# A change to a kernel

A Trainium2 kernel in Tile. Each change is traced through the code before it is run; then its result is given, and at the end why.

## The inputs

From the reference program:

~~~python
kernel_name = 'mk_sandwich_d1_jaxref_r4_36db59'
~~~

The reference program's inputs, by name, type and shape:

~~~text
L0_attn_x: float32 [8, 512, 512]
L0_attn_W_dkv: float32 [512, 128]
L0_attn_b_dkv: float32 [128]
L0_attn_W_dq: float32 [512, 128]
L0_attn_b_dq: float32 [128]
L0_attn_W_uk: float32 [128, 0]
L0_attn_b_uk: float32 [0]
L0_attn_W_uv: float32 [128, 512]
L0_attn_b_uv: float32 [512]
L0_attn_W_uq: float32 [128, 0]
L0_attn_b_uq: float32 [0]
L0_attn_W_qr: float32 [128, 512]
L0_attn_b_qr: float32 [512]
L0_attn_W_kr: float32 [512, 512]
L0_attn_b_kr: float32 [512]
L0_attn_W_o: float32 [512, 512]
L0_attn_b_o: float32 [512]
L0_ffn_SU_ug: float32 [512]
L0_ffn_SU_dp: float32 [2048]
L0_ffn_Wscale_ug: float32 [4096]
L0_ffn_Wscale_dp: float32 [512]
L0_ffn_W_up: float32 [2048, 512]
L0_ffn_W_gate: float32 [2048, 512]
L0_ffn_W_down: float32 [512, 2048]
~~~

## The kernel

This version passes the check below. Parts that the changes do not touch are left out, as marked.

~~~python
import math
from contextlib import ExitStack
import concourse.bass as bass
import concourse.tile as tile
from concourse import mybir
from concourse.bass import ds, ts
from concourse.masks import make_identity
from concourse._compat import with_exitstack
F32 = mybir.dt.float32
BF16 = mybir.dt.bfloat16
I32 = mybir.dt.int32
AF = mybir.ActivationFunctionType
ALU = mybir.AluOpType
AX = mybir.AxisListType
P = 128
NB, S, D = 8, 512, 512
DH, GH = 32, 4
NK = D // P
NT = S // P
INTER = 2048
NI = INTER // P
EPS = 1e-5
QSCALE = 1.0 / math.sqrt(DH)
C_BDKV, C_BDQ, C_BKR, C_BQR = 0, 1, 2, 6
C_SU, C_SUDP, C_WSU, C_WSG, C_BUV, C_END = 10, 14, 30, 46, 62, 66
# ... lines 26 to 45 left out
):
    nc = tc.nc
    PSUM = bass.MemoryType.PSUM
    const = ctx.enter_context(tc.tile_pool(name="const", bufs=1))
    stat = ctx.enter_context(tc.tile_pool(name="stat", bufs=12))
    dram = ctx.enter_context(tc.tile_pool(name="x1", bufs=1, space=bass.MemoryType.DRAM))
    x1d = [dram.tile([S, D], F32, name=f"x1d{b}", tag=f"x1d{b}") for b in range(NB)]
    ident = const.tile([P, P], F32, name="ident")
    make_identity(nc, ident)
    nhalf = const.tile([P, NT], F32, name="nhalf")
    nc.vector.memset(nhalf, -0.5)
    pv = const.tile([P, C_END], F32, name="pv")
    nc.gpsimd.dma_start(out=pv, in_=pvec)
    h128 = const.tile([P, P], F32, name="h128")
    wsdp_bc = const.tile([P, D], F32, name="wsdp_bc")
    su = const.tile([P, NK, 1], F32, name="su")
    wsu = const.tile([P, NI], F32, name="wsu")
    bqs = const.tile([P, NK], F32, name="bqs")
    def scales():
        nc.vector.tensor_scalar_mul(bqs, pv[:, C_BQR : C_BQR + NK], QSCALE)
        nc.vector.tensor_scalar_mul(su[:, :, 0], pv[:, C_SU : C_SU + NK], 1.0 / math.sqrt(D))
        nc.vector.tensor_mul(wsu, pv[:, C_WSU : C_WSU + NI], pv[:, C_SUDP : C_SUDP + NI])
        nc.vector.tensor_scalar_mul(wsu, wsu, 1.0 / math.sqrt(INTER))
    eps = const.tile([P, NT], F32, name="eps")
    nc.vector.memset(eps, EPS)
    qkv = ctx.enter_context(tc.tile_pool(name="a_qkv", bufs=2))
    xpool = ctx.enter_context(tc.tile_pool(name="a_x", bufs=1))
    xt_p = ctx.enter_context(tc.tile_pool(name="a_xt", bufs=2))
    def bn(dst, src, name):
        st = stat.tile([P, 6], F32, tag="st", name=f"st_{name}")
        nc.vector.bn_stats(out=st, in_=src)
        nc.vector.bn_aggr(out=dst, in_=st)
    def inverse_std(mv, n, name):
        rs = stat.tile([P, NT], F32, tag="rs", name=f"rs_{name}")
        nc.gpsimd.tensor_add(rs[:, :n], mv[:, :n, 1], eps[:, :n])
        nc.gpsimd.tensor_tensor(rs[:, :n], rs[:, :n], nhalf[:, :n], ALU.pow)
        return rs
    def shift_of(mv, rs, n, name):
        sh = stat.tile([P, NT], F32, tag="sh", name=f"sh_{name}")
        nc.vector.scalar_tensor_tensor(
            sh[:, :n], mv[:, :n, 0], -1.0, rs[:, :n], ALU.mult, ALU.mult
        )
        return sh
    NP = NB // 2
    NH = NI // 2
    units = [(p, i, w) for p in range(NP) for i in range(NH) for w in "gu"]
    A11, A12, S3, A22, S1, S2, S4 = range(7)
    wsrc = {"g": w_gateT, "u": w_upT}
    wsd, wt = {}, {}
    wdd = dram.tile([P, NI * D], F32, name="wdd", tag="wdd")
    def load_unit(p, i, what):
        u = units.index((p, i, what))
        pool, tag = (xpool, "x") if u % 3 == 0 else (xt_p, "xT")
        t = pool.tile([P, NT, D], F32, tag=tag, name=f"w_{p}_{i}_{what}")
        w = t.rearrange("p t d -> p (t d)").rearrange("p (s k m) -> p s k m", k=2, m=P)
        wt[p, i, what] = w
        if p > 0:
            nc.sync.dma_start(
                out=w[:, 0:7].rearrange("p s k m -> p (s k m)"), in_=wsd[i, "raw" if what == "u" and not deep_pair(p, i) else what]
            )
            return
        for h in range(2):
            nc.sync.dma_start(
# ... lines 109 to 111 left out
    def combine(i, what):
        w = wt[0, i, what]
        nc.gpsimd.tensor_add(w[:, S1], w[:, S3], w[:, A22])
        nc.gpsimd.tensor_sub(w[:, S3], w[:, A11], w[:, S3])
        nc.gpsimd.tensor_sub(w[:, S2], w[:, S1], w[:, A11])
        nc.gpsimd.tensor_sub(w[:, S4], w[:, A12], w[:, S2])
    def deep_pair(p, i):
        return p > 1 or p == 1 and i > 0
    def keep_unit(i, what):
        w = wt[0, i, what][:, 0:7]
        name = "raw" if what == "u" and not deep_pair(1, i) else what
        if name != "u" or name == "raw":
            wsd[i, name] = dram.tile(
                [P, 7 * 2 * P], F32, name=f"wsd_{i}_{name}", tag=f"wsd{i}{name}"
            )
            nc.sync.dma_start(out=wsd[i, name], in_=w.rearrange("p s k m -> p (s k m)"))
        if what == "g":
            return
        wsd[i, "u"] = dram.tile([P, 7 * 2 * P], F32, name=f"wsd_{i}_u", tag=f"wsd{i}u")
        d = wsd[i, "u"].rearrange("p (s k m) -> p s k m", k=2, m=P)
        nc.sync.dma_start(out=d[:, 1:6:2], in_=w[:, 1:6:2])
        nc.sync.dma_start(out=d[:, 0:7:2, 1], in_=w[:, 0:7:2, 1])
        nc.sync.dma_start(out=d[:, 0:7:2, 0], in_=s3[i])
# ... lines 135 to 137 left out
    def in_load(j):
        b, t = rows[j]
        xrow[j] = room["xin"](f"xin_{b}_{t}")
        nc.sync.dma_start(out=xrow[j], in_=x1d[b][ts(t, P), :])
    def in_stats(j):
        mv = stat.tile([P, NT, 2], F32, tag="mvf", name=f"mvf_{j}")
        bn(mv[:, 0, :], xrow[j], f"f{j}")
        xrow[j] = xrow[j], mv, inverse_std(mv, 1, f"f{j}")
    def in_shift(j):
        xr_, mv, rs = xrow[j]
        xrow[j] = xr_, rs, shift_of(mv, rs, 1, f"f{j}")
    def in_norm(j):
        xr_, rs, sh = xrow[j]
        nc.scalar.activation(xr_, xr_, AF.Identity, bias=sh[:, 0:1], scale=rs[:, 0:1])
        xrow[j] = xr_
    def in_step(j, had, n):
        if had:
            in_had(j)
            if j + 2 < n:
                in_shift(j + 2)
            return
        in_flip(j)
        if j + 3 < n:
            in_load(j + 3)
        if j + 1 < n:
            in_norm(j + 1)
        if j + 2 < n:
            in_stats(j + 2)
    def in_flip(j):
        ps = room["bank"](f"fxt_{j}").rearrange("p (k q) -> p k q", k=NK)
        for k in range(NK):
            nc.tensor.transpose(ps[:, k, :], xrow[j][:, ts(k, P)], ident)
        xflat[j] = room["flat"](f"xflat_{j}")
        nc.vector.tensor_mul(xflat[j], ps, su.to_broadcast([P, NK, P]))
    def in_had(j):
        b, t = rows[j]
        if t == 0:
            xb[b] = qkv.tile([P, NK, S], F32, tag=("kT", "qT")[b % 2], name=f"xb_{b}")
# ... lines 176 to 187 left out
    def operand(p, k):
        b11, b21 = xb[2 * p][:, 0:2], xb[2 * p][:, 2:4]
        b12, b22 = xb[2 * p + 1][:, 0:2], xb[2 * p + 1][:, 2:4]
        if k == 0:
            ops[p] = {"B11": b11, "B21": b21, "B22": b22}
        o = ops[p]
        if k < 2:
            o[f"home{k}"] = qkv.tile([P, NT, D], F32, tag="v", name=f"T{k + 1}_{p}")
        o[f"T{k + 1}"] = o[f"home{k % 2}"][:, 2 * (k // 2) : 2 * (k // 2) + 2]
        a, b = [(b12, b11), (b22, o.get("T1")), (b22, b12), (b21, o.get("T2"))][k]
        nc.vector.tensor_sub(o[f"T{k + 1}"], a, b)
    with ExitStack() as actx:
        wa = actx.enter_context(tc.tile_pool(name="wa", bufs=1))
        row = actx.enter_context(tc.tile_pool(name="a_row", bufs=4))
        cproj = actx.enter_context(tc.tile_pool(name="a_c", bufs=1))
        rp = actx.enter_context(tc.tile_pool(name="a_rope", bufs=3))
        pp = actx.enter_context(tc.tile_pool(name="a_p", bufs=1))
        fo = actx.enter_context(tc.tile_pool(name="a_fold", bufs=1))
        op = actx.enter_context(tc.tile_pool(name="a_o", bufs=2))
        sm = actx.enter_context(tc.tile_pool(name="a_sm", bufs=2))
        ps_s = actx.enter_context(tc.tile_pool(name="ps_s", bufs=3, space=PSUM))
        ps_o = actx.enter_context(tc.tile_pool(name="ps_o", bufs=1, space=PSUM))
        ps_f = actx.enter_context(tc.tile_pool(name="ps_f", bufs=1, space=PSUM))
        rdram = actx.enter_context(
            tc.tile_pool(name="rd", bufs=2, space=bass.MemoryType.DRAM)
# ... lines 213 to 215 left out
        def load_x(b, by=1):
            xs[b] = xpool.tile([P, NT, D], F32, tag="x", name=f"x{b}")
            xv = x[b].rearrange("(c p) d -> p c d", p=P)
            for c in range(0, NT, by):
                nc.sync.dma_start(out=xs[b][:, c : c + by, :], in_=xv[:, c : c + by, :])
        def load_row(b, t):
            if b < NB - 1:
                xr[b, t] = row.tile([P, D], F32, tag="xr", name=f"xr_{b}_{t}", bufs=2)
            else:
                xr[b, t] = fo.tile(
                    [P, D], F32, tag="wwza"[t], name=f"xr_{b}_{t}", bufs=2 - t // 2
                )
            nc.sync.dma_start(out=xr[b, t], in_=x[b, ts(t, P), :])
        load_x(0)
        wdkv_sb = wa.tile([P, NK, P], F32, name="wdkv_sb")
        wdq_sb = wa.tile([P, NK, P], F32, name="wdq_sb")
        wkr_sb = wa.tile([P, NK, D], F32, name="wkr_sb")
        wuv_sb = wa.tile([P, D], F32, name="wuv_sb")
        wqr_sb = wa.tile([P, D], F32, name="wqr_sb")
        wo_sb = wa.tile([P, NK, D], F32, name="wo_sb")
        cs = wa.tile([P, 2, S], F32, name="cs")
# ... lines 237 to 240 left out
        ident_b = wa.tile([P, P], BF16, name="ident_b")
        ones_b = wa.tile([P, P], BF16, name="ones_b")
        ones_f = wa.tile([P, DH], F32, name="ones_f")
        bo3 = wa.tile([P, D], BF16, name="bo3")
        parts = []
        for i in range(2):
            parts.append(wa.tile([P, NT, GH, DH], BF16, name=f"parts{i}"))
# ... lines 248 to 250 left out
        def bank(wide, name):
            if wide or end:
                return ps_s.tile([P, 2, S], F32, tag="s", name=name)[:, 0, :]
            return ps_f.tile([P, S], F32, tag="f", name=name)
        made, small = [], []
        def out_bias_in():
            lin = row.tile([P, S], F32, tag="y", name="bo_in")
            nc.sync.dma_start(out=lin, in_=b_o.partition_broadcast(P))
            rep = row.tile([P, S], F32, tag="y", name="buv_rep")
            repv = rep.rearrange("p (k q) -> p k q", k=NK)
            for k in range(NK):
                nc.vector.tensor_scalar(
                    repv[:, k, :], ident, 0.0, pv[:, C_BUV + k : C_BUV + k + 1], ALU.mult, ALU.add
                )
            made.append((lin, repv))
        def out_bias():
            lin, repv = made.pop()
            ps = bank(False, "ps_bo")
            for k in range(NK):
# ... lines 270 to 273 left out
            hi = row.tile([P, S], F32, tag="y", name="bo_hi")
            def upper_row():
                nc.vector.tensor_single_scalar(
                    hi.bitcast(I32), lin.bitcast(I32), -65536, op=ALU.bitwise_and
                )
            def keep(src, r):
                if r == 0:
                    nc.vector.tensor_scalar_mul(bo3, src, ident[:, 0:1])
                else:
                    nc.vector.scalar_tensor_tensor(
                        bo3, src, ident[:, r : r + 1], bo3, ALU.mult, ALU.add
                    )
            for r in range(2):
                small.append(upper_row)
                small.append(lambda r=r: keep(hi, r))
                small.append(lambda: nc.vector.tensor_sub(lin, lin, hi))
            small.append(lambda: keep(lin, 2))
        stats = {}
        def x_stats(b, t):
            if t == 0:
                stats[b] = stat.tile([P, NT, 2], F32, tag="mvx", name=f"mvx_{b}")
            bn(stats[b][:, t, :], xs[b][:, t, :], f"x{b}_{t}")
            if t == NT - 1:
                stats[b] = stats[b], inverse_std(stats[b], NT, f"x{b}")
        def x_shift(b):
            mv, rs = stats[b]
            stats[b] = rs, shift_of(mv, rs, NT, f"x{b}")
        def x_norm(b, t):
            rs, sh = stats[b]
            xn[b, t] = row.tile([P, D], F32, tag="xn", name=f"xn_{b}_{t}", bufs=3)
            nc.scalar.activation(
                xn[b, t], xs[b][:, t, :], AF.Identity, bias=sh[:, t : t + 1], scale=rs[:, t : t + 1]
            )
        def x_flip(b, t, wide=False):
            if t == 0:
                xT[b] = xt_p.tile([P, NK, S], F32, tag="xT", name=f"xT_{b}")
            ps = bank(wide, f"xt_{b}_{t}").rearrange("p (k q) -> p k q", k=NK)
            for k in range(NK):
                nc.tensor.transpose(ps[:, k, :], xn[b, t][:, ts(k, P)], ident)
            def leave():
                nc.scalar.copy(xT[b][:, :, ts(t, P)], ps)
            if wide:
                return leave
            leave()
        def compress(b, what, wide=False):
            w, col = {"ckv": (wdkv_sb, C_BDKV), "cq": (wdq_sb, C_BDQ)}[what]
            ps = bank(wide, f"ps_{what}_{b}")
            for k in range(NK):
                nc.tensor.matmul(
                    ps, lhsT=w[:, k, :], rhs=xT[b][:, k, :], start=(k == 0), stop=(k == NK - 1)
                )
            c = cproj.tile([P, S], F32, tag=what, name=f"{what}_{b}")
            nc.scalar.activation(c, ps, AF.Identity, bias=pv[:, col : col + 1])
            cT[b, what] = c
        def rotate(dst, ps, bias, scale, name, first=None, second=None):
            lin = rp.tile([P, S], F32, tag="lin", name=f"lin_{name}")
            nc.scalar.activation(lin, ps, AF.Identity, bias=bias, scale=scale)
            def rest():
                rot = rp.tile([P, S], F32, tag="rot", name=f"rot_{name}", bufs=2)
                nc.vector.stream_shuffle(rot, lin, swap)
                (first or nc.gpsimd).tensor_mul(lin, lin, cs[:, 0, :])
                (second or nc.gpsimd).tensor_mul(rot, rot, cs[:, 1, :])
                (first or nc.gpsimd).tensor_add(dst, lin, rot)
            turns.append(rest)
        turns = []
        def turn():
            while turns:
                turns.pop(0)()
        def key(b, g, wide=False):
            if g == 0:
                kT[b] = qkv.tile([P, NK, S], F32, tag="kT", name=f"kT_{b}")
# ... lines 345 to 353 left out
            rotate(
                kT[b][:, g, :], ps, pv[:, C_BKR + g : C_BKR + g + 1], 1.0, f"k{b}_{g}",
                None, nc.vector if wide and g and b == 0 else None,
            )
        def query(b, g, wide=False):
            if g == 0:
                qT[b] = qkv.tile([P, NK, S], F32, tag="qT", name=f"qT_{b}")
            ps = bank(wide, f"ps_q_{b}_{g}")
            nc.tensor.matmul(
                ps, lhsT=wqr_sb[:, ts(g, P)], rhs=cT[b, "cq"], start=True, stop=True
            )
            rotate(
                qT[b][:, g, :], ps, bqs[:, g : g + 1], QSCALE, f"q{b}_{g}",
                nc.vector if wide and b == g == 0 else None, nc.vector if wide and b == 0 else None,
            )
        def value(b, t, wide=False):
            if t == 0:
                vv[b] = qkv.tile([P, NT, D], F32, tag="v", name=f"v_{b}")
            ps = bank(wide, f"ps_v_{b}_{t}")
            nc.tensor.matmul(
                ps, lhsT=cT[b, "ckv"][:, ts(t, P)], rhs=wuv_sb, start=True, stop=True
            )
            nc.scalar.copy(vv[b][:, t, :], ps)
        NF = D // 16
        folds = []
        def fold_load(n):
            w = fo.tile([P, NI, NF], F32, tag="w", name=f"fw_{n}", bufs=2)
            nc.sync.dma_start(
                out=w, in_=w_downT[:, ts(n, NF)].rearrange("(c p) m -> p c m", p=P)
            )
            folds.append((n, w))
        def fold(n, wide=False):
# ... lines 386 to 388 left out
            z = fo.tile([P, NI, NF], F32, tag="z", name=f"fz_{n}")
            a = fo.tile([P, NI, NF], F32, tag="a", name=f"fa_{n}")
            nc.scalar.copy(z, ps)
            def level(src, dst, h):
                sv = src.rearrange("p (a t b) n -> p a t (b n)", t=2, b=h)
                dv = dst.rearrange("p (a t b) n -> p a t (b n)", t=2, b=h)
                nc.vector.tensor_add(dv[:, :, 0, :], sv[:, :, 0, :], sv[:, :, 1, :])
                nc.vector.tensor_sub(dv[:, :, 1, :], sv[:, :, 0, :], sv[:, :, 1, :])
            def keep():
                nc.sync.dma_start(
                    out=wdd.rearrange("p (c m) -> p c m", c=NI)[:, :, ts(n, NF)], in_=w
                )
            levels.extend(
                [
                    lambda: level(z, a, 1),
                    lambda: level(a, z, 2),
                    lambda: level(z, a, 4),
                    lambda: level(a, w, 8),
                    keep,
                ]
            )
        levels = []
        brow, nms, pt, o_ps, o_sb, rec = {}, {}, {}, {}, {}, {}
        NG = NB * NK
        def row_max(n, qc):
            b, g = divmod(n, NK)
            if qc == 0:
                nms[n] = sm.tile([P, NT, GH], F32, tag="nm", name=f"nm_{n}")
            sp = [
                ps_s.tile([P, 2, S], F32, tag="s", name=f"s_{n}_{qc}_{h}") for h in range(2)
# ... lines 419 to 432 left out
        def split(n):
            m, rest = parts[n % 2], nms[n]
            for i in range(2):
                nc.gpsimd.tensor_copy(m[:, :, :, i], rest)
                nc.gpsimd.tensor_sub(rest, rest, m[:, :, :, i])
            nc.gpsimd.tensor_copy(m[:, :, :, 2], rest)
        def bias_rows(n):
            ps = ps_f.tile([P, NT, P], BF16, tag="f", name=f"ps_b_{n}")
            for qc in range(NT):
                nc.tensor.transpose(
                    ps[:, qc, :], parts[n % 2][:, qc].rearrange("p j r -> p (j r)"), ident_b
                )
            brow[n] = sm.tile([P, NT, P], BF16, tag="brow", name=f"brow_{n}")
            nc.scalar.copy(brow[n], ps)
        def scores_t(n, c):
            b, g = divmod(n, NK)
            sp = [
                ps_s.tile([P, 2, S], F32, tag="s", name=f"t_{n}_{c}_{h}") for h in range(2)
# ... lines 451 to 469 left out
            def weight(h):
                pt[n, c, h] = pp.tile(
                    [P, 2, S], F32, tag=f"p{c % 2}{h}", name=f"p_{n}_{c}_{h}", bufs=3 - c % 2
                )
                nc.scalar.activation(pt[n, c, h], sp[h], AF.Exp)
            weight(0)
            return lambda: weight(1)
        def add_up(n, c):
            for j in range(GH):
                into = pt[n, c - 1, j // 2][:, j % 2, :]
                nc.gpsimd.tensor_add(into, into, pt[n, c, j // 2][:, j % 2, :])
        def add_pairs(n):
            for h in range(2):
                into = pt[n, 2, h]
                nc.vector.tensor_add(into, into, pt[n, 0, h])
        def weigh(n, c):
            b, g = divmod(n, NK)
            if c == 0:
                o_ps[n] = ps_o.tile([P, S], F32, tag="o", name=f"ops_{n}")
            for j in range(GH):
                nc.tensor.matmul(
                    o_ps[n][j * DH : (j + 1) * DH, :],
                    lhsT=vv[b][:, c, ds(g * P + j * DH, DH)],
                    rhs=pt[n, c, j // 2][:, j % 2, :],
                    start=(c == 0),
                    stop=(c == NT - 1),
                )
        def weighed(n):
            o_sb[n] = op.tile([P, S], F32, tag="osb", name=f"osb_{n}")
            nc.scalar.copy(o_sb[n], o_ps[n])
        def sums(n, parts=(2,)):
            ps = ps_f.tile([P, S], F32, tag="f", name=f"l_{n}")
# ... lines 502 to 510 left out
            rec[n] = op.tile([P, S], F32, tag="rec", name=f"rec_{n}")
            if n == NG - 1:
                nc.vector.reciprocal(rec[n], ps)
                return
            nc.scalar.copy(rec[n], ps)
            lc[n] = sm.tile([P, S // DH], F32, tag="lc", name=f"lc_{n}")
# ... lines 517 to 519 left out
        def invert(n):
            rc = sm.tile([P, S // DH], F32, tag="rc", name=f"rc_{n}")
            nc.vector.reciprocal(rc, lc[n])
            rd = rdram.tile([GH, S], F32, tag="rd", name=f"rd_{n}")
            nc.sync.dma_start(out=rd.rearrange("j (c e) -> (j c) e", c=DH), in_=rc)
            for j in range(GH):
                rows = slice(j * DH, (j + 1) * DH)
                nc.sync.dma_start(out=rec[n][rows, :], in_=rd[j].partition_broadcast(DH))
        lc, oT, ys = {}, {}, {}
        def divide(n):
            b, g = divmod(n, NK)
            if g == 0:
                oT[b] = op.tile([P, NK, S], F32, tag="oT", name=f"oT_{b}", bufs=1)
            nc.vector.tensor_mul(oT[b][:, g, :], o_sb[n], rec[n])
        def out_part(ps, b, qc, k):
            if k == 0:
                nc.tensor.matmul(ps, lhsT=ones_b, rhs=bo3, start=True, stop=False)
            nc.tensor.matmul(
                ps,
                lhsT=oT[b][:, k, ts(qc, P)],
                rhs=wo_sb[:, k, :],
                start=False,
                stop=(k == NK - 1),
            )
        def out_copy(ps, b, qc):
            ys[b, qc] = row.tile([P, D], F32, tag="y", name=f"y_{b}_{qc}")
            nc.scalar.copy(ys[b, qc], ps)
        def out_proj(b, qc):
            ps = bank(False, f"ps_y_{b}_{qc}")
            for k in range(NK):
                out_part(ps, b, qc, k)
            out_copy(ps, b, qc)
        def out_stats(b, qc):
            mv = stat.tile([P, NT, 2], F32, tag="mvy", name=f"mvy_{b}_{qc}")
            bn(mv[:, 0, :], ys[b, qc], f"y{b}_{qc}")
            ys[b, qc] = ys[b, qc], (mv, inverse_std(mv, 1, f"y{b}_{qc}"))
            if b < NB - 1:
                load_row(b, qc)
        def out_shift(b, qc):
            y, (mv, rs) = ys[b, qc]
            ys[b, qc] = y, rs, shift_of(mv, rs, 1, f"y{b}_{qc}")
        def residual(b, qc):
            y, rs, sh = ys.pop((b, qc))
            nc.scalar.activation(y, y, AF.Identity, bias=sh[:, 0:1], scale=rs[:, 0:1])
            nc.gpsimd.tensor_add(y, xr[b, qc], y)
            ys[b, qc] = y
        def store(b, qc):
            nc.sync.dma_start(out=x1d[b][ts(qc, P), :], in_=ys.pop((b, qc)))
        AHEAD = NT + 2
        awake = stat.tile([P, NT], F32, tag="sh", name="awake")
        nc.scalar.activation(awake, nhalf, AF.Exp)
        mv0, norm0 = [], []
        def first_shift(t):
            norm0[t] = norm0[t], shift_of(mv0[t], norm0[t], 1, f"x0_{t}")
        for t in range(NT):
            mv0.append(stat.tile([P, NT, 2], F32, tag="mvx", name=f"mvx_0_{t}"))
# ... lines 576 to 581 left out
        for t in range(NT):
            xn[0, t] = row.tile([P, D], F32, tag="xn", name=f"xn_0_{t}", bufs=3)
            rs, sh = norm0[t]
            nc.scalar.activation(
                xn[0, t], xs[0][:, t, :], AF.Identity, bias=sh[:, 0:1], scale=rs[:, 0:1]
            )
            if leaves:
# ... lines 589 to 632 left out
        BETWEEN = {
# ... lines 634 to 636 left out
        BEHIND = {
# ... lines 638 to 643 left out
        OUT = {7: 0, 8: 1, 9: 2, 10: 3}
        APART = {n: (0, 2) for n in range(NG - NK, NG - 2)}
        APART[NG - 2], APART[NG - 1] = (0, 2, 3), (0, 1, 2, 3)
        FOLDS = [4, 9, 14, 20, 26, 31] + [
            NK * NT * b + i for b in range(2, NB - 1) for i in (4, 10)
        ]
        READ = [0] + [g - 3 for g in FOLDS[1:]]
        TWO = (8, 9, 10, 12, 14, 15)
        def piece(table, b, i, wide=False):
            if b == 0 and table is BEHIND and i == 8:
                out_bias()
            if i in table:
                fn, d, what = table[i]
                if 0 <= b + d < NB:
                    fn(b + d, what, *([True] if wide else []))
            if NK * NT * b + i in FOLDS and (table is BETWEEN) == (i in TWO):
                fold(FOLDS.index(NK * NT * b + i), wide)
            if b == NB - 1 and (i, table is BEHIND) in ENTRY:
                in_step(*ENTRY[i, table is BEHIND], 2 * NT)
# ... lines 663 to 666 left out
        ENTRY = {place: divmod(s, 2) for s, place in enumerate(places)}
        room["xin"] = lambda name: row.tile([P, D], F32, tag="xn", name=name, bufs=3)
        room["flat"] = lambda name: rp.tile([P, S], F32, tag="lin", name=name).rearrange(
# ... lines 670 to 672 left out
        room["z"] = lambda name: rp.tile([P, S], F32, tag="rot", name=name, bufs=2).rearrange(
            "p (k q) -> p k q", k=NK
        )
        room["bank"] = lambda name: bank(False, name)
        def early(b, i):
            if b > 0 and i - 3 in OUT:
                residual(b - 1, OUT[i - 3])
            if b + 2 < NB and i in (12, 14, 15):
                x_norm(b + 2, max(i - 13, 0))
            if i == 0 and 0 < b + 1 < NB:
                x_norm(b + 1, 3)
        def later(b, i):
            if b > 0 and i - 1 in OUT:
                out_stats(b - 1, OUT[i - 1])
            if b > 0 and i - 2 in OUT:
                out_shift(b - 1, OUT[i - 2])
            if b > 0 and i - 5 in OUT:
                store(b - 1, OUT[i - 5])
            if b + 2 < NB:
                if i == 4:
                    load_x(b + 2, NT)
                elif 7 <= i < 11:
                    x_stats(b + 2, i - 7)
                elif i == 11:
                    x_shift(b + 2)
        for t in range(NG * NT):
# ... lines 699 to 703 left out
            ends_group = c == NT - 1 and n + 1 < NG
            if not ends_group:
                second()
            turn()
# ... lines 708 to 716 left out
            if ends_group:
                bias_rows(n + 1)
                second()
            if c == 1 and n < NG - 1 or c == 3 and n < NG - 2:
                add_up(n, c)
            if n > NG - NK:
                if c == 1:
                    sums(n - 1, APART[n - 1])
            elif c == 2 and n > 0:
                sums(n - 1)
            if not last_steps and (i not in TWO or b == NB - 1):
                piece(BETWEEN, b, i)
            if c == 0 and n > 0:
                weighed(n - 1)
            u = t + AHEAD
            if u < NG * NT:
                row_max(*divmod(u, NT))
                if u % NT == NT - 1:
                    split(u // NT)
            early(b, i)
            turn()
            if c == 0 and 0 < n <= NG - NK:
                add_pairs(n - 1)
            later(b, i)
            if b == 0 and i == 6:
                out_bias_in()
            if levels and i > 0:
                levels.pop(0)()
            if small:
                small.pop(0)()
            if t in READ:
                fold_load(READ.index(t))
            if b == NB - 2 and i == 12:
                for j in range(3):
                    in_load(j)
            elif b == NB - 2 and i == 13:
                in_stats(0)
                in_stats(1)
            elif b == NB - 2 and i == 14:
                in_shift(0)
                in_shift(1)
            elif b == NB - 2 and i == 15:
                in_norm(0)
            elif b == NB - 1 and 2 <= i < 5:
                load_unit(*units[i - 2])
            elif b == NB - 1 and 12 <= i:
                load_row(b, i - 12)
            elif b == NB - 1 and i == 8:
                combine(*units[0][1:])
            if i in TWO and b < NB - 1:
# ... lines 767 to 773 left out
        last = [
            ps_s.tile([P, 2, S], F32, tag="s", name=f"ps_y_{b}_{h}") for h in range(2)
        ]
        last = [last[qc // 2][:, qc % 2, :] for qc in range(NT)]
        while levels:
            levels.pop(0)()
        in_had(6)
        for k in range(NK):
            if k == 1:
                in_flip(7)
            elif k == 2:
                in_had(7)
                divide(NG - 2)
                sums(NG - 1, APART[NG - 1])
                divide(NG - 1)
            for qc in range(NT):
                out_part(last[qc], b, qc, k)
        for k in range(4):
            operand(0, k)
        for qc in range(NT):
            out_copy(last[qc], b, qc)
            out_stats(b, qc)
        for qc in range(NT):
            out_shift(b, qc)
        for qc in range(NT):
            y, rs, sh = ys.pop((b, qc))
            nc.vector.tensor_scalar(y, y, rs[:, 0:1], sh[:, 0:1], ALU.mult, ALU.add)
            nc.gpsimd.tensor_add(y, xr[b, qc], y)
            nc.gpsimd.dma_start(out=x1d[b][ts(qc, P), :], in_=y)
    fctx = ctx.enter_context(ExitStack())
    fctx.enter_context(tc.manual_schedule())
    fw = fctx.enter_context(tc.tile_pool(name="fw", bufs=1, reuse_waits="tile"))
    fs = fctx.enter_context(tc.tile_pool(name="fs", bufs=1, reuse_waits="tile"))
    ps_y = fctx.enter_context(tc.tile_pool(name="ps_y", bufs=1, space=PSUM, reuse_waits="tile"))
    ps_u = fctx.enter_context(tc.tile_pool(name="ps_u", bufs=4, space=PSUM, reuse_waits="tile"))
    def ubank(name):
        return ps_u.tile([P, S], F32, tag="u", name=name)
    room["xin"] = lambda name: fw.tile([P, D], F32, tag="xin", name=name, bufs=3)
    for j in range(2 * NT, 2 * NT + 3):
        in_load(j)
    HS = S // 2
    DEEP = {1: "B11", 5: "T1", 7: "T3", 3: "B22"}
    SLOT = {1: A11, 2: A12, 6: S2, 5: S1, 7: S3, 3: S4, 4: A22}
    OPERAND = {1: "B11", 2: "B21", 6: "T2", 5: "T1", 7: "T3", 3: "B22", 4: "T4"}
    tt, w2, w2d = {}, {}, {}
    def deep_operand(p, n):
        tt[p, n] = fs.tile([P, 3, HS], F32, tag=f"tt{n}", name=f"tt{n}_{p}")
        x_, t = ops[p][DEEP[n]], tt[p, n]
        nc.vector.tensor_sub(t[:, 0], x_[:, 0, HS:], x_[:, 0, :HS])
        nc.vector.tensor_sub(t[:, 1], x_[:, 1, HS:], t[:, 0])
        nc.vector.tensor_sub(t[:, 2], x_[:, 1, :HS], t[:, 1])
    def deep_last(p, n):
        x_ = ops[p][DEEP[n]]
        nc.vector.tensor_sub(x_[:, 0, HS:], x_[:, 1, HS:], x_[:, 0, HS:])
    def deep_weights(i):
        if i > 0:
            w2[i] = fs.tile([P, 3, 4, P], F32, tag="w2", name=f"w2_0_{i}")
            s3[i] = fs.tile([P, 4, P], F32, tag="h3", name=f"s3_{i}")
        wg, wu, t = wt[0, i, "g"], wt[0, i, "u"], w2[i]
        nc.vector.tensor_add(t[:, 0], wu[:, 0:8:2, 0], wu[:, 0:8:2, 1])
        nc.vector.tensor_sub(s3[i], wg[:, 0:8:2, 0], wu[:, 0:8:2, 0])
        nc.vector.tensor_sub(t[:, 1], t[:, 0], wg[:, 0:8:2, 0])
        nc.vector.tensor_sub(t[:, 2], wg[:, 0:8:2, 1], t[:, 1])
    def deep_keep(i):
        w2d[i] = dram.tile([P, 12 * P], F32, name=f"w2d_{i}", tag=f"w2d{i}")
        nc.sync.dma_start(out=w2d[i], in_=w2[i].rearrange("p a b m -> p (a b m)"))
    def deep_load(p, i):
        w2[i] = fs.tile([P, 3, 4, P], F32, tag="w2", name=f"w2_{p}_{i}")
        nc.sync.dma_start(out=w2[i].rearrange("p a b m -> p (a b m)"), in_=w2d[i])
    w2[0] = fs.tile([P, 3, 4, P], F32, tag="w2", name="w2_0_0")
    s3[0] = fs.tile([P, 4, P], F32, tag="h3", name="s3_0")
    for n in ("m1", "m5", "c11", "u2", "c12", "u3", "c22"):
        fs.tile([P, S], F32, tag=n, name=f"{n}_room")
    for n in DEEP:
        fs.tile([P, 3, HS], F32, tag=f"tt{n}", name=f"tt{n}_room")
    psy0 = [ps_y.tile([P, D], F32, tag=f"y{t}", name=f"psy_0_{t}") for t in range(NT)]
    ubank("u0")
    def order_of(b):
        return [f for i in range(NH) for f in ((i, i + NH) if b % 2 == 0 else (i + NH, i))]
    wd_order = [f for b in range(NB - 1) for f in order_of(b)]
    wds = []
    def wd_load():
        if len(wds) < len(wd_order):
            t = fw.tile([P, D], F32, tag="wd", name=f"wd_{len(wds)}", bufs=4)
            nc.sync.dma_start(out=t, in_=wdd[:, ts(wd_order[len(wds)], D)])
            wds.append(t)
    wd_last = []
    def wd_load_last():
        n = len(wd_last)
        if n % 4 == 0:
            pool, tag = [(qkv, "kT"), (qkv, "qT"), (xt_p, "xT"), (xt_p, "xT")][n // 4]
            wd_home.append(pool.tile([P, NT, D], F32, tag=tag, name=f"wdl_{n // 4}"))
        wd_last.append(wd_home[-1][:, n % 4])
        nc.sync.dma_start(out=wd_last[n], in_=wdd[:, ts(order_of(NB - 1)[n], D)])
    wd_home = []
    room["flat"] = lambda name: fs.tile([P, NK, P], F32, tag="xflat", name=name)
    room["z"] = lambda name: fs.tile([P, NK, P], F32, tag="xz", name=name)
    room["a"] = lambda name: fs.tile([P, NK, P], F32, tag="xa", name=name)
    room["bank"] = ubank
    def product(p, i, what, n):
        w, rhs = wt[p, i, what], ops[p][OPERAND[n]]
        ps = ubank(f"{what}{n}_{p}_{i}")
        for k in range(2):
            nc.tensor.matmul(
                ps, lhsT=w[:, SLOT[n], k, :], rhs=rhs[:, k, :], start=k == 0, stop=k == 1
            )
        return ps
    def deep(p, i, n, gate, up, parts):
        x_, t, slot = ops[p][DEEP[n]], tt[p, n], SLOT[n]
        wg, wu, s = wt[p, i, "g"], wt[p, i, "u"], w2[i][:, :, slot // 2]
        lhs = {
            1: wg[:, slot, 0], 2: wg[:, slot, 1], 6: s[:, 1], 5: s[:, 0],
            7: wu[:, slot, 0], 3: s[:, 2], 4: wu[:, slot, 1],
        }
        rhs = {
# ... lines 889 to 891 left out
        def small(m):
            ps = ubank(f"d{n}{m}_{p}_{i}")[:, :HS]
            nc.tensor.matmul(ps, lhsT=lhs[m], rhs=rhs[m], start=True, stop=True)
            return ps
        def temp(m):
            return fs.tile(
                [P, HS], F32, tag=f"d{m}", name=f"d{m}{n}_{p}_{i}", bufs=2 if m in ("m5", "u3") else 1
            )
        def part():
            if parts:
                parts.pop(0)()
        m1, m5, u2, u3 = (temp(m) for m in ("m1", "m5", "u2", "u3"))
        nc.scalar.copy(m1, small(1))
        nc.vector.tensor_add(gate[:, :HS], small(2), m1)
# ... lines 906 to 908 left out
        part()
        nc.vector.tensor_add(u3, small(7), u2)
        nc.gpsimd.tensor_add(up[:, HS:], u3, m5)
        nc.vector.tensor_add(gate[:, HS:], small(3), u2)
        nc.gpsimd.tensor_add(gate[:, HS:], gate[:, HS:], m5)
        part()
        nc.vector.tensor_add(up[:, :HS], small(4), u3)
        while parts:
            part()
    gs = {}
    waiting = {b: [] for b in range(NB)}
    free = list(range(20))
    turn_of = [0]
    now = [0]
    held = {}
    late = []
    def seven(p, i, what, filler, early, middle, hook):
        two = deep_pair(p, i)
        def temp(n):
            return fs.tile([P, S], F32, tag=n, name=f"{n}{what}_{p}_{i}")
        def get(n, tag, parts=()):
            if what == "g":
                g = temp(tag)
                held[n] = fs.tile([P, S], F32, tag=f"h{n}", name=f"h{n}_{p}_{i}")
                deep(p, i, n, g, held[n], list(parts))
                hook(n)
                return g
            return held.pop(n)
        def use(c, b, half):
            f = i + half * NH
            if what == "g":
                wsg = pv[:, C_WSG + f : C_WSG + f + 1]
                s = fs.tile([P, S], F32, tag="sig", name=f"s_{b}_{f}", bufs=5)
                nc.scalar.activation(s, c, AF.Sigmoid, scale=wsg)
                gs[b, f] = s
                return lambda: nc.vector.scalar_tensor_tensor(s, c, wsg, s, ALU.mult, ALU.mult)
            made = now[0]
            def rest():
                home = free.pop(0)
                g = fs.tile([P, S], F32, tag=f"g{home}", name=f"g_{b}_{f}")
                nc.vector.scalar_tensor_tensor(
                    g, c, wsu[:, f : f + 1], gs.pop((b, f)), ALU.mult, ALU.mult
                )
                waiting[b].append((f, g, home, made))
            return rest
        def catch_up():
            while late:
                late.pop(0)()
        bA, bB = 2 * p, 2 * p + 1
        c11, u2, c22 = (temp(n) for n in ("c11", "u2", "c22"))
        if not two:
            m1, m5, u3, c12 = (temp(n) for n in ("m1", "m5", "u3", "c12"))
            nc.scalar.copy(m1, product(p, i, what, 1))
            nc.vector.tensor_add(c11, product(p, i, what, 2), m1)
            catch_up()
            nc.vector.tensor_add(u2, product(p, i, what, 6), m1)
            use(c11, bA, 0)()
            nc.scalar.copy(m5, product(p, i, what, 5))
            nc.vector.tensor_add(u3, product(p, i, what, 7), u2)
            nc.gpsimd.tensor_add(c22, u3, m5)
            nc.vector.tensor_add(c12, product(p, i, what, 3), u2)
            nc.gpsimd.tensor_add(c12, c12, m5)
            middle()
            filler()
            nc.vector.tensor_add(u3, product(p, i, what, 4), u3)
            late.append(use(c22, bB, 1))
            late.append(use(c12, bB, 0))
            late.append(use(u3, bA, 1))
            return
        m1 = get(1, "m1", down_parts() if what == "g" else ())
        if what == "g":
            catch_up()
        nc.vector.tensor_add(c11, product(p, i, what, 2), m1)
        if what == "u":
            catch_up()
        scaling = use(c11, bA, 0)
        early()
        m5 = get(5, "m5", down_parts() if what == "g" else ())
        nc.vector.tensor_add(u2, product(p, i, what, 6), m1)
        scaling()
        u3 = get(7, "u3")
        nc.gpsimd.tensor_add(u3, u3, u2)
        nc.gpsimd.tensor_add(c22, u3, m5)
        nc.gpsimd.tensor_add(m5, m5, u2)
        middle()
        c12 = get(3, "c12", down_parts() if what == "g" and i > 0 else ())
        nc.gpsimd.tensor_add(c12, c12, m5)
        filler()
        nc.vector.tensor_add(u3, product(p, i, what, 4), u3)
        hook(4)
        late.append(use(c22, bB, 1))
        late.append(use(c12, bB, 0))
        late.append(use(u3, bA, 1))
    psy = {}
    ends = []
    def down_parts():
        b = turn_of[0]
        if b == NB - 1 or not waiting[b] or waiting[b][0][3] >= now[0]:
            return []
        f, g, home, _ = waiting[b].pop(0)
        if b not in psy:
            psy[b] = 0, psy0 if b == 0 else [
                ps_y.tile([P, D], F32, tag=f"y{t}", name=f"psy_{b}_{t}") for t in range(NT)
            ]
        n, ys_ = psy[b]
        w = wds[b * NI + n]
        assert wd_order[b * NI + n] == f
        def part(t):
            nc.tensor.matmul(
                ys_[t], lhsT=g[:, ts(t, P)], rhs=w, start=n == 0, stop=n == NI - 1
            )
            if t == NT - 1:
                free.append(home)
                wd_load()
                if n == NI - 1:
                    finish(b, ys_)
        psy[b] = n + 1, ys_
        if n == NI - 1:
            turn_of[0] += 1
        return [lambda t=t: part(t) for t in range(NT)]
    def down():
        for part in down_parts():
            part()
    def finish(b, ps):
        y = fs.tile([P, NT, D], F32, tag="fy", name=f"fy_{b}")
        mv = stat.tile([P, NT, 2], F32, tag="mvo", name=f"mvo_{b}", bufs=2)
# ... lines 1035 to 1037 left out
        def residuals(t):
            for t in (t, t + 1):
                r.append(fs.tile([P, D], F32, tag=f"xres{t % 2}", name=f"xres_{b}_{t}"))
                nc.sync.dma_start(out=r[t], in_=x1d[b][ts(t, P), :])
        def norms(t):
            for t in (t, t + 1):
                bn(mv[:, t, :], y[:, t], f"o{b}_{t}")
            if t == NT - 1:
                sr.append(inverse_std(mv, NT, f"o{b}"))
                residuals(0)
        def close(t):
            if t == 0:
                sr.append(shift_of(mv, sr[0], NT, f"o{b}"))
            rs, sh = sr
            for t in (t, t + 1):
                nc.scalar.activation(
                    y[:, t], y[:, t], AF.Identity, bias=sh[:, t : t + 1], scale=rs[:, t : t + 1]
                )
                nc.gpsimd.tensor_add(y[:, t], r[t], y[:, t])
                nc.sync.dma_start(out=out[b, ts(t, P), :], in_=y[:, t])
            if t == 1:
                residuals(2)
        for stage in (norms, close):
            for t in (0, 2):
                ends.append(lambda stage=stage, t=t: stage(t))
    def proceed():
        if ends:
            ends.pop(0)()
    CUTS = [0, 1, 2, 3, 5, 6, 7, 9, 10, 11, 12, 13, 14, 15, 16, 16, 16]
    FIRST_CUTS = [0, 0, 0, 1, 2, 3, 5, 6, 7, 9, 10, 11, 13, 14, 15, 16, 16]
    first = 2 * NT
    for _ in range(4):
        wd_load()
    for u, (p, i, what) in enumerate(units):
        slot = u % (2 * NH)
        last = slot == 2 * NH - 1
        two = deep_pair(p, i)
        cuts = CUTS if p else FIRST_CUTS
        now[0] = u
        if 1 <= u and u + 2 < len(units):
            load_unit(*units[u + 2])
        if what == "u" and u + 1 < len(units) and deep_pair(*units[u + 1][:2]):
            deep_load(*units[u + 1][:2])
        if p == 0:
            if what == "u":
                deep_keep(i)
            keep_unit(i, what)
            if u + 1 < 2 * NH:
                combine(*units[u + 1][1:])
        if p == NP - 1 and 2 <= slot < 10:
            wd_load_last()
        elif u >= len(units) - 2:
            for _ in range(4):
                wd_load_last()
        steps = []
        if p + 1 < NP:
            for s in range(cuts[slot], cuts[slot + 1]):
                steps.append((2 * NT * (p + 1) + s // 2, s % 2, len(rows)))
        def early():
            if steps:
                in_step(*steps.pop(0))
        def middle():
            if u == 1:
                in_stats(first)
                in_stats(first + 1)
            while steps:
                in_step(*steps.pop(0))
            proceed()
            if p == 0 and what == "g":
                deep_weights(i)
        def filler():
            if what == "u" or not two:
                down()
            if not two and p == 1:
                for n in list(DEEP)[2 * slot : 2 * slot + 2]:
                    deep_operand(p, n)
            if last and p + 1 < NP:
                if two:
                    deep_operand(p + 1, 5)
                    deep_operand(p + 1, 7)
                    deep_last(p + 1, 1)
                    deep_last(p + 1, 7)
                else:
                    operand(p + 1, 0)
                    operand(p + 1, 2)
        def hook(n):
            if n == 1 and slot == 0:
                operand(p, 3)
                deep_last(p, 5)
                deep_last(p, 3)
            if slot != 2 * NH - 2 or p + 1 == NP:
                return
            if n == 1:
                ops[p + 1] = {"B11": xb[2 * p + 2][:, 0:2]}
                deep_operand(p + 1, 1)
            elif n == 7:
                operand(p + 1, 0)
            elif n == 4:
                operand(p + 1, 2)
                deep_operand(p + 1, 3)
        seven(p, i, what, filler, early, middle, hook)
        if u == 1:
            in_shift(first)
            in_shift(first + 1)
            in_norm(first)
        if last and p + 1 < NP:
            operand(p + 1, 1)
            if not two:
                operand(p + 1, 3)
        if (p, slot) == (1, 1):
            for n in DEEP:
                deep_last(p, n)
        if not two or last or what == "u" and i == 0:
            down()
    while late:
        late.pop(0)()
    b = NB - 1
    blocks = [g for _, g, _, _ in waiting[b]]
    assert order_of(b) == [f for f, _, _, _ in waiting[b]]
    def down_rows(ps, t, lo, hi):
        for n in range(lo, hi):
            nc.tensor.matmul(
                ps, lhsT=blocks[n][:, ts(t, P)], rhs=wd_last[n], start=n == 0, stop=n == NI - 1
            )
    def end_rows(ps, t, eng):
        y = fs.tile([P, D], F32, tag=f"h{(1, 5, 7, 3)[t]}", name=f"fy_{b}_{t}")
        nc.vector.tensor_mul(y, ps, wsdp_bc)
        mv = stat.tile([P, NT, 2], F32, tag="mvf", name=f"mvz_{t}")
        bn(mv[:, 0, :], y, f"z{t}")
        rs = inverse_std(mv, 1, f"z{t}")
        sh = shift_of(mv, rs, 1, f"z{t}")
        nc.scalar.activation(y, y, AF.Identity, bias=sh[:, 0:1], scale=rs[:, 0:1])
        eng.tensor_add(y, rest[t], y)
        nc.sync.dma_start(out=out[b, ts(t, P), :], in_=y)
    now[0] = len(units)
    ps = ubank("psz_0")
    down_rows(ps, 0, 0, NI - 2)
    while turn_of[0] < b:
        down()
    while ends:
        proceed()
    down_rows(ps, 0, NI - 2, NI)
    rest = []
    for t in range(NT):
        rest.append(fs.tile([P, D], F32, tag="sig", name=f"xres_{b}_{t}", bufs=5))
        nc.sync.dma_start(out=rest[t], in_=x1d[b][ts(t, P), :])
    for t in range(NT):
        if t + 1 < NT:
            following = ubank(f"psz_{t + 1}")
            down_rows(following, t + 1, 0, NI)
        end_rows(ps, t, nc.vector if t == NT - 1 else nc.gpsimd)
        ps = following
def _rope_table():
    import numpy as np
    inv = np.float32(1.0) / np.float32(10000.0) ** (
        np.arange(0, DH, 2, dtype=np.float32) / np.float32(DH)
    )
    f = np.arange(S, dtype=np.float32)[:, None] * inv[None, :].astype(np.float32)
    emb = np.concatenate([f, f], axis=-1).T.astype(np.float64)
    sign = np.where(np.arange(DH) < DH // 2, -1.0, 1.0)[:, None]
    t = np.stack([np.cos(emb), np.sin(emb) * sign], axis=1).astype(np.float32)
    return np.ascontiguousarray(np.tile(t, (P // DH, 1, 1)))
def _hadamard():
    import numpy as np
    h = np.ones((1, 1), np.float32)
    while h.shape[0] < P:
        h = np.block([[h, h], [h, -h]])
    return np.ascontiguousarray(h.astype(np.float32))
def kernel(**inputs):
    import numpy as np
    import concourse.bacc as bacc
    from concourse.bass_utils import run_bass_kernel_spmd
    a = {k: np.asarray(v) for k, v in inputs.items()}
    at = lambda n: a["L0_attn_" + n]
    ff = lambda n: a["L0_ffn_" + n]
    packed = [at("b_dkv"), at("b_dq"), at("b_kr"), at("b_qr"), ff("SU_ug"), ff("SU_dp"), ff("Wscale_ug"), at("b_uv")]
    given = {
# ... lines 1215 to 1232 left out
    for name, v in given.items():
        v = np.ascontiguousarray(v)
        arrays[f"in_{name}"] = v
        args.append(
            nc.dram_tensor(f"in_{name}", v.shape, mybir.dt.from_np(v.dtype), kind="ExternalInput").ap()
        )
    args.append(nc.dram_tensor("out_0", (NB, S, D), F32, kind="ExternalOutput").ap())
    with tile.TileContext(nc) as tc:
        sandwich_kernel(tc, *args)
    r = run_bass_kernel_spmd(nc, [arrays], core_ids=[0])
    return r.results[0]["out_0"]
~~~

## The check

Each version is built for the chip and then run in the instruction-level simulator with its race detector on. The run must end, and the outputs must be finite and agree with the reference within bounds. A version can fail by a data race, a semaphore race, a deadlock, NaN or inf, wrong values, a read of memory that it has not written, or a refusal by the build. The simulator fills memory that was never written with NaN and refuses most reads of bytes that still belong to an earlier tile. Tile gives a tile its slot at its first write; tiles of one tag take their slots in the order in which the code first writes them, while other ready work may be reordered; a deadlock over slots is found when the kernel is built. The race detector takes semaphore waits and drains, with what follows from them, as order. Queue order serves between TensorE's matmuls and transposes, except in the row-tile case below; on another engine it does not order a compute instruction's write after an earlier compute instruction's read, whatever the distance. It also counts as data races, when nothing orders them, two engines on one PSUM bank and 32-partition quadrant, reads included; two matmuls from different row tiles of one tiling mode into one bank and quadrant; and two Pool instructions in which different Q7 cores both read or both write the same 16 partitions, the cores being counted from each operand's start partition. A wait on an engine's compute instruction covers its earlier compute instructions. Most reads of SBUF or PSUM bytes last written under another tensor's name are refused, padding included.

## Change 1, to the kernel above

~~~diff
--- before.py
+++ after.py
@@ -82,6 +82,9 @@
         return rs
     def shift_of(mv, rs, n, name):
         sh = stat.tile([P, NT], F32, tag="sh", name=f"sh_{name}")
+        if n == 1:
+            nc.vector.tensor_scalar(sh[:, 0:1], mv[:, 0, 0:1], rs[:, 0:1], -1.0, ALU.mult, ALU.mult)
+            return sh
         nc.vector.scalar_tensor_tensor(
             sh[:, :n], mv[:, :n, 0], -1.0, rs[:, :n], ALU.mult, ALU.mult
         )
@@ -740,7 +743,7 @@
             later(b, i)
             if b == 0 and i == 6:
                 out_bias_in()
-            if levels and i > 0:
+            if levels and (c > 0 or 0 < i and b < 2):
                 levels.pop(0)()
             if small:
                 small.pop(0)()
@@ -934,15 +937,15 @@
                 hook(n)
                 return g
             return held.pop(n)
+        made = now[0]
         def use(c, b, half):
             f = i + half * NH
             if what == "g":
                 wsg = pv[:, C_WSG + f : C_WSG + f + 1]
-                s = fs.tile([P, S], F32, tag="sig", name=f"s_{b}_{f}", bufs=5)
-                nc.scalar.activation(s, c, AF.Sigmoid, scale=wsg)
+                s = fs.tile([P, S], F32, tag="sig", name=f"s_{b}_{f}", bufs=4)
+                nc.scalar.activation(s, c, AF.Silu, scale=wsg)
                 gs[b, f] = s
-                return lambda: nc.vector.scalar_tensor_tensor(s, c, wsg, s, ALU.mult, ALU.mult)
-            made = now[0]
+                return lambda: None
             def rest():
                 home = free.pop(0)
                 g = fs.tile([P, S], F32, tag=f"g{home}", name=f"g_{b}_{f}")
@@ -971,9 +974,7 @@
             middle()
             filler()
             nc.vector.tensor_add(u3, product(p, i, what, 4), u3)
-            late.append(use(c22, bB, 1))
-            late.append(use(c12, bB, 0))
-            late.append(use(u3, bA, 1))
+            late.extend([lambda: use(c22, bB, 1)(), lambda: use(c12, bB, 0)(), lambda: use(u3, bA, 1)()])
             return
         m1 = get(1, "m1", down_parts() if what == "g" else ())
         if what == "g":
@@ -981,11 +982,12 @@
         nc.vector.tensor_add(c11, product(p, i, what, 2), m1)
         if what == "u":
             catch_up()
-        scaling = use(c11, bA, 0)
         early()
         m5 = get(5, "m5", down_parts() if what == "g" else ())
+        scaling = use(c11, bA, 0)
         nc.vector.tensor_add(u2, product(p, i, what, 6), m1)
         scaling()
+        hook(6)
         u3 = get(7, "u3")
         nc.gpsimd.tensor_add(u3, u3, u2)
         nc.gpsimd.tensor_add(c22, u3, m5)
@@ -996,9 +998,7 @@
         filler()
         nc.vector.tensor_add(u3, product(p, i, what, 4), u3)
         hook(4)
-        late.append(use(c22, bB, 1))
-        late.append(use(c12, bB, 0))
-        late.append(use(u3, bA, 1))
+        late.extend([lambda: use(c22, bB, 1)(), lambda: use(c12, bB, 0)(), lambda: use(u3, bA, 1)()])
     psy = {}
     ends = []
     def down_parts():
@@ -1079,9 +1079,10 @@
         if what == "u" and u + 1 < len(units) and deep_pair(*units[u + 1][:2]):
             deep_load(*units[u + 1][:2])
         if p == 0:
-            if what == "u":
+            if what == "u" and i > 0:
                 deep_keep(i)
-            keep_unit(i, what)
+            if u != 1:
+                keep_unit(i, what)
             if u + 1 < 2 * NH:
                 combine(*units[u + 1][1:])
         if p == NP - 1 and 2 <= slot < 10:
@@ -1094,16 +1095,21 @@
             for s in range(cuts[slot], cuts[slot + 1]):
                 steps.append((2 * NT * (p + 1) + s // 2, s % 2, len(rows)))
         def early():
+            if last and two and p + 1 < NP:
+                deep_operand(p + 1, 5)
+                deep_operand(p + 1, 7)
+                deep_last(p + 1, 1)
             if steps:
                 in_step(*steps.pop(0))
         def middle():
             if u == 1:
+                deep_weights(0)
                 in_stats(first)
                 in_stats(first + 1)
             while steps:
                 in_step(*steps.pop(0))
             proceed()
-            if p == 0 and what == "g":
+            if p == 0 and what == "g" and i > 0:
                 deep_weights(i)
         def filler():
             if what == "u" or not two:
@@ -1112,19 +1118,17 @@
                 for n in list(DEEP)[2 * slot : 2 * slot + 2]:
                     deep_operand(p, n)
             if last and p + 1 < NP:
-                if two:
-                    deep_operand(p + 1, 5)
-                    deep_operand(p + 1, 7)
-                    deep_last(p + 1, 1)
-                    deep_last(p + 1, 7)
-                else:
+                if not two:
                     operand(p + 1, 0)
                     operand(p + 1, 2)
         def hook(n):
-            if n == 1 and slot == 0:
+            if slot == 0 and n == 1:
+                deep_last(p, 5)
+            elif slot == 0 and n == 6:
+                deep_last(p, 3)
                 operand(p, 3)
-                deep_last(p, 5)
-                deep_last(p, 3)
+            elif last and n == 6 and p + 1 < NP:
+                deep_last(p + 1, 7)
             if slot != 2 * NH - 2 or p + 1 == NP:
                 return
             if n == 1:
@@ -1137,6 +1141,8 @@
                 deep_operand(p + 1, 3)
         seven(p, i, what, filler, early, middle, hook)
         if u == 1:
+            deep_keep(0)
+            keep_unit(0, "u")
             in_shift(first)
             in_shift(first + 1)
             in_norm(first)
@@ -1179,7 +1185,7 @@
     down_rows(ps, 0, NI - 2, NI)
     rest = []
     for t in range(NT):
-        rest.append(fs.tile([P, D], F32, tag="sig", name=f"xres_{b}_{t}", bufs=5))
+        rest.append(fs.tile([P, D], F32, tag="sig", name=f"xres_{b}_{t}", bufs=4))
         nc.sync.dma_start(out=rest[t], in_=x1d[b][ts(t, P), :])
     for t in range(NT):
         if t + 1 < NT:
~~~

### Trace

1. The hunks in order.
- `shift_of`: for n == 1, a VectorE `tensor_scalar` writes `sh[:, 0:1]`.
- Attention loop: `levels` pops when `c > 0`, or when `0 < i and b < 2` (tags "w", "z", "a").
- `use`: Silu replaces Sigmoid plus multiply, "sig" has 4 buffers, and `made` is taken once per `seven`.
- Non-deep tail of `seven`: the three `use` calls move inside the late lambdas.
- Deep path: `use(c11, bA, 0)` goes after `get(5)`, `hook(6)` is new, and the tail is again lazy.
- Unit loop: `deep_keep(0)` and `keep_unit(0, "u")` move to after `seven` of u=1, and `deep_weights(0)` moves from u=0 to `middle` of u=1.
- `early`, `filler`, `hook`: `deep_operand` and `deep_last` calls for p+1 move, as do `operand(p, 3)` and `deep_last(p, 3)`.
- `rest` tiles: "sig" with 4 buffers.

2. `shift_of`. The old result is mean * -1 * rs. The new one is (mean * rs) * -1, with `mv[:, 0, 0:1]` of shape [P, 1] as input and `rs[:, 0:1]` as pointer scalar. Consumers of the n == 1 form read only `sh[:, 0:1]`. The unwritten columns 1..3 are therefore not read, as `bias=sh[:, 0:1]` in `in_norm` and `residual` shows. Sound.

3. Can slower `levels` pops overrun "w" (2 buffers), "z" or "a"? FOLDS holds 31, 36, 42, 52, 58. Step i=15 is in TWO.
- Fold 31 should come after the pop of t=31, because the TWO branch follows the pops; its body is partly left out.
- Its levels pop at t=33, 34, 35, 37 and 38, because c=0 at 36. At fold 36 its third level, the last read of z, is already queued at 35. The load for fold 36 at t=33 finds one other w live.
- Fold 36 pops at 39, 41, 42, 43, 45. The load for 42 is at t=39, after fold 31's keep at 38. Fold 42 writes z after the z read popped at 42.
- Fold 42 pops at 46, 47, 49, 50, 51, ahead of fold 52. Fold 52 pops at 53, 54, 55, 57, 58.
- The last fold (b=6, i=10) keeps at b=7, i=1. The `load_row` calls that reuse these tags begin at i=12.
The counts close.

4. Silu arithmetic. `nc.scalar.activation(s, c, AF.Silu, scale=wsg)` gives x·sigmoid(x) with x = wsg·c. The removed code gave (c·wsg)·sigmoid(wsg·c), which is equal. The Trainium skill's page "ScalarE: Activation LUTs" lists Silu among the functions and applies scale before the function. The values hold.

5. Do four "sig" buffers suffice?
- Unit g writes one (c11). The `catch_up` of the following u unit writes three, so four are live.
- That u unit's own c11 `rest` pops one. The next g unit's `catch_up` pops three before its own `use(c11...)`, in both paths.
- The fifth first write therefore follows the reader of the first. At the end, `while late` consumes the remaining three before `rest` is allocated.
Four is enough.

6. Are the late operands intact? c22, c12 and u3 of one unit are read in the next unit's `catch_up`. In the non-deep path only m1 and c11 are written before it. In the deep g path `get(1)` writes "m1" and "h1" first, while the pending reads are c22, h3 and h7. `made` equals the producing unit's u, since `now[0]` is set before `seven`. No overlap.

7. Deep operands, p=2, slot 0. `hook(1)` updates T1 before `deep(5)`. `hook(6)` updates B22 before `deep(3)`, and then forms T4 = B21 - T2, which does not involve B22. T4's first reader is product 4. T2 came from `operand(p + 1, 1)` after the previous `seven`, before T1 was changed. Correct order.

8. Last slot of p=1. `early` reads T1 and T3 of p=2, formed at `hook(7)` and `hook(4)` of slot 14. The tt5 and tt7 tiles of p=1 are last read by `deep` in slot 14, because a u unit takes its results from `held.pop`. `deep_last(p + 1, 7)` follows `deep_operand(p + 1, 7)`. CUTS[14] = CUTS[15] = CUTS[16] = 16, so no row step still writes xb there. Closed.

9. Deferred unit 0 work: who still holds the sources?
- `deep_weights(0)` reads `wg = wt[0, 0, "g"]` and `wu = wt[0, 0, "u"]`. The first is units[0]. In `load_unit`, `(xpool, "x") if u % 3 == 0` puts it in pool `a_x`, which has `bufs=1`.
- At u=1 the loop body opens with `if 1 <= u and u + 2 < len(units): load_unit(*units[u + 2])`, which is units[3] = (0, 1, "u"). 3 % 3 is 0, so it has tag "x" in the same single slot. Its first write is the sync DMA for p == 0, `nc.sync.dma_start(`, whose arguments are partly left out.
- After that write, still in u=1, `middle` runs `deep_weights(0)`, which reads `wg[:, 0:8:2, 0]` and `wg[:, 0:8:2, 1]` of the old tile.
- Before the change this read was in u=0 and preceded the load. For i > 0 it still precedes: unit 2i reads, and unit 2i+1 loads over it.

10. What does the builder make of this? The first write of units[3] needs the "x" slot. The slot is freed only when every accessor of units[0] has been placed, and `deep_weights(0)` is an accessor that comes later in the code. This region runs under `tc.manual_schedule()`, which points to code order being kept. The load then wants a slot whose release depends on an instruction behind it, and that is a slot deadlock found by the build.

11. Could independent queues save it? Between the load and `deep_weights(0)`, does VectorE need anything from sync's queue behind the load? For u=1 there is no `deep_load`, no steps (FIRST_CUTS[1] = FIRST_CUTS[2] = 0) and no `ends`, and `down` comes after `middle`. A scheduler that lets VectorE pass the blocked DMA would find no cycle, and units[3] would arrive late but correct. The outcome turns on whether the manual schedule holds code order across engines.

12. The other deferred reads. `keep_unit(0, "u")` reads units[1] in "xT", whose successor units[4] is loaded at u=2. s3[0] (tag "h3") and w2[0] are read by the DMAs after `seven`, and the next writers are in `deep_weights(1)` at u=2. Those are ordered.

13. Weighing. Arithmetic, the sig ring, the hooks and the folds hold. The one fault is the read of units[0] placed behind the first write of units[3] in a one-buffer tag. If code order is kept, the likely first failure is a slot deadlock at build. A pass remains possible if the engines are ordered separately, and a refused stale read is less likely.

Verdict before the run: it deadlocks (chance of passing: 30 in 100).

### Result

The version passed the check. It also gave the right result on a Trainium2 chip.

## Why change 1 passed

A near version deadlocked:

~~~text
DeadlockException: Deadlock detected!
Tile fw_6_2212 (needed by I-2213, InstDMACopy from kernel.py::384) is waiting for a slot of tag 'w' of pool 'a_fold' (bufs=2); all of that tag's slots are held by fw_4_1606, fw_5_1942.
If the tiles on a line above must be live at the same time, raise bufs= for their tag or give some of them another tag.
  line 1246, in kernel: with tile.TileContext(nc) as tc:
~~~

From that version to this one:

~~~diff
--- before.py
+++ after.py
@@ -744,5 +744,5 @@
             if b == 0 and i == 6:
                 out_bias_in()
-            if levels and (c > 0 or len(levels) > 4 and i > 0):
+            if levels and (c > 0 or 0 < i and b < 2):
                 levels.pop(0)()
             if small:
~~~

The place where it could most easily have broken is the two-slot ring of tag "w". `fold_load(6)` runs at t=33, after that trip's pop. It needs the slot of fw_4, which only fold 4's `keep` releases.

In this version `0 < i and b < 2` pops on every trip but i=0 for the first two batches, exactly as `i > 0` did. Fold 4 (t=26) pops at 27 to 31, so its `keep` precedes the load. From b=2 on, pops at c=0 stop. Fold 5 then keeps at 38, before the load at 39. Fold 6 keeps at 45, before the load at 49.

The near version popped at c=0 only with `len(levels) > 4`. If folds with i outside TWO also follow the pops (their call is left out, so likely), 8 entries stand after t=20. The queue is still 2 long at t=26 and 7 after fold 4 is added. After t=31 two fold-4 entries remain. The pop at 33 is `level(a, w, 8)`, and `keep` is still queued when the load asks for a slot. That matches the message: fw_6 waits while fw_4 and fw_5 hold both slots.

The rule that fits the message: a load cannot take a slot whose release is traced behind it when the holders cannot finish first. Here the load of fw_6 and the `keep` of fw_4 are both `nc.sync` DMAs.

The trace in hindsight. Steps 9 to 11 followed a real reordering. `load_unit(*units[u + 2])` at u=1 is traced before `deep_weights(0)`, though it needs the slot whose old tile that call reads.

Step 10 then assumed that `tc.manual_schedule()` holds one code order across engines and called this a build deadlock. Step 11 had already shown the way out. The load is a sync DMA and the reader is VectorE work. Nothing on VectorE before `deep_weights(0)` at u=1 needs the new tile or later sync work. `deep_keep(0)` and `keep_unit(0, "u")` come after `seven`, so they do not block it. The stated rule lets other ready work be reordered, and the pass fits this. Step 13 set that absence of a cycle aside and forecast a deadlock.

Step 3's pop numbers stand on recount, and it closed the real risk for fold 5 onward. It did not say that `0 < i and b < 2` equals the old `i > 0` for b below 2, which settles the earlier folds.

To carry over. When a change thins the trips that drain a queue of deferred work, count each release against the next load of that ring. When a load is traced before an old tile's last read, look for an actual cycle between engine queues before forecasting a deadlock.
